# A change to a kernel

A Trainium2 kernel in Tile for eight cores. Each change is traced through the code before it is run; then its result is given, and at the end why.

## The inputs

From the reference program:

~~~python
kernel_name = 'mk_decoder_preln_d1_seqx_r8_658dee'
~~~

The reference program's inputs, by name, type and shape, before any split over the cores:

~~~text
x: bfloat16 [2, 512, 128]
ctx_768: bfloat16 [2, 32, 96]
L0_attn_W_attn: bfloat16 [128, 384]
L0_attn_b_attn: bfloat16 [384]
L0_attn_W_proj: bfloat16 [128, 128]
L0_attn_b_proj: bfloat16 [128]
L0_xattn_Wq: bfloat16 [128, 1024]
L0_xattn_Wk: bfloat16 [96, 1024]
L0_xattn_Wv: bfloat16 [96, 1024]
L0_xattn_Wo: bfloat16 [1024, 128]
L0_xattn_bo: bfloat16 [128]
L0_ffn_router_w: bfloat16 [8, 128]
L0_ffn_gate_w: bfloat16 [8, 352, 128]
L0_ffn_up_w: bfloat16 [8, 352, 128]
L0_ffn_down_w: bfloat16 [8, 128, 352]
~~~

## The kernel

This version passes the check below.

~~~python
import math
from concourse import mybir
import concourse.bass as bass
F32 = mybir.dt.float32
F32R = mybir.dt.float32r
F16 = mybir.dt.float16
BF = mybir.dt.bfloat16
U32 = mybir.dt.uint32
ACT = mybir.ActivationFunctionType
ALU = mybir.AluOpType
AX = mybir.AxisListType
EPS = 1e-5
RS8 = 8.0 ** -0.5
def input_shard_spec():
    eight = ("core_a", "core_b", "hbm")
    four = ("core_b", "hbm")
    return {
        "x": ("core_a", None, None),
        "ctx_768": ("core_a", None, None),
        "L0_xattn_Wq": (None, four),
        "L0_xattn_Wk": (None, four),
        "L0_xattn_Wv": (None, four),
        "L0_xattn_Wo": (four, None),
        "L0_ffn_gate_w": (eight, None, None),
        "L0_ffn_up_w": (eight, None, None),
        "L0_ffn_down_w": (eight, None, None),
    }
def kernel(tc, ins, outs):
    nc = tc.nc
    E = mybir.EngineType
    with tc.sbuf_pool(name="sb", bufs=1) as sb, tc.psum_pool(name="psM", bufs=3) as psM, \
            tc.psum_pool(name="psW", bufs=1) as psW:
        with tc.manual_schedule(engines={E.PE, E.DVE, E.Activation, E.Pool, E.SP}):
            body(tc, nc, ins, outs[0], sb, psM, psW)
def body(tc, nc, ins, out, sb, psM, psW):
    V, S, G, T = nc.vector, nc.scalar, nc.gpsimd, nc.tensor
    D = nc.sync
    x = ins["x"][0]
    groups = [list(range(8))]
    WT = 1088
    AB = 272
    def t(name, shape, dt):
        return sb.tile(shape, dt, name=name)
    def pm(shape, dt, name):
        return psM.tile(shape, dt, name=name, tag="m")
    wqkv = t("wqkv", [128, 384], BF)
    D.dma_start(out=wqkv[:], in_=ins["L0_attn_W_attn"][:, :])
    xk = t("xk", [128, 4, 128], BF)
    for a in range(2):
        D.dma_start(out=xk[:, 2 * a:2 * a + 2, :],
                    in_=x[256 * a:256 * a + 256, :].rearrange("(k p) d -> p k d", k=2))
    pid_a = S.partition_id()
    xo = t("xo", [128, 1, 128], BF)
    S.dma_start(out=xo[:], in_=x.rearrange("(p j) d -> p j d", j=4)[:, bass.ds(pid_a % 4, 1), :])
    S.preload_act_table_set("natural_log_exp_and_others")
    brow = t("brow", [1, 640], BF)
    D.dma_start(out=brow[:, 0:384], in_=ins["L0_attn_b_attn"][None, :])
    ctx = t("ctx", [32, 96], BF)
    D.dma_start(out=ctx[:], in_=ins["ctx_768"][0])
    rw = t("rw", [8, 128], BF)
    D.dma_start(out=rw[:], in_=ins["L0_ffn_router_w"][:, :])
    cwq = t("cwq", [128, 256], BF)
    D.dma_start(out=cwq[:], in_=ins["L0_xattn_Wq"][:, :])
    gn = t("gn", [88, 4, 128], BF)
    un = t("un", [88, 4, 128], BF)
    dn = t("dn", [128, 352], BF)
    D.dma_start(out=gn[:], in_=ins["L0_ffn_gate_w"][0].rearrange("(c p) h -> p c h", c=4))
    D.dma_start(out=un[:], in_=ins["L0_ffn_up_w"][0].rearrange("(c p) h -> p c h", c=4))
    cwk = t("cwk", [96, 256], BF)
    D.dma_start(out=cwk[:], in_=ins["L0_xattn_Wk"][:, :])
    cwv = t("cwv", [96, 256], BF)
    D.dma_start(out=cwv[:], in_=ins["L0_xattn_Wv"][:, :])
    cwo = t("cwo", [128, 2, 128], BF)
    D.dma_start(out=cwo[:], in_=ins["L0_xattn_Wo"].rearrange("(c p) f -> p c f", c=2))
    D.dma_start(out=dn[:], in_=ins["L0_ffn_down_w"][0])
    wp = t("wp", [128, 128], BF)
    D.dma_start(out=wp[:], in_=ins["L0_attn_W_proj"][:, :])
    D.dma_start(out=brow[:, 384:512], in_=ins["L0_attn_b_proj"][None, :])
    D.dma_start(out=brow[:, 512:640], in_=ins["L0_xattn_bo"][None, :])
    bq, bv, bp, bo = brow[:, 0:128], brow[:, 256:384], brow[:, 384:512], brow[:, 512:640]
    idf = t("idf", [128, 128], F32)
    G.memset(idf[:], 0.0)
    G.affine_select(out=idf[:], in_=idf[:], compare_op=ALU.not_equal, fill=1.0, base=0,
                    pattern=[[-1, 128]], channel_multiplier=1)
    m3 = t("m3", [128, 4, 4], F32)
    G.memset(m3[:], 1.0)
    G.affine_select(out=m3[:], in_=m3[:], compare_op=ALU.is_ge, fill=0.0, base=0,
                    pattern=[[-8, 4], [-32, 4]], channel_multiplier=1)
    G.affine_select(out=m3[:], in_=m3[:], compare_op=ALU.is_ge, fill=0.0, base=7,
                    pattern=[[8, 4], [32, 4]], channel_multiplier=-1)
    mall = t("mall", [128, 4, 32], BF)
    G.memset(mall[:], 1.0)
    G.affine_select(out=mall[:], in_=mall[:], compare_op=ALU.is_ge, fill=0.0, base=0,
                    pattern=[[1, 4], [4, 32]], channel_multiplier=-1)
    iot = t("iot", [128, 8], F32)
    G.iota(iot[:], pattern=[[1, 8]], base=0, channel_multiplier=0, allow_small_or_imprecise_dtypes=True)
    kvd = t("kvd", [128, 4, 64], F16)
    G.memset(kvd[:], 0.0)
    wt = t("wt", [128, WT], BF)
    G.memset(wt[96:128, 960:1088], 0.0)
    pid_g = G.partition_id()
    mj = t("mj", [128, 1, 32], BF)
    G.tensor_copy(mj[:], mall[:, bass.ds(pid_g % 4, 1), :])
    zb = t("zb", [128, 512], BF)
    V.memset(zb[:], 0.0)
    cst = t("cst", [128, 2], F32)
    V.memset(cst[:, 0:1], EPS)
    V.memset(cst[:, 1:2], math.log(RS8))
    eps, lrs = cst[:, 0:1], cst[:, 1:2]
    onesr = t("onesr", [1, 128], BF)
    V.memset(onesr[:], 1.0)
    idb = t("idb", [128, 128], BF)
    idh = t("idh", [128, 128], F16)
    idr = t("idr", [128, 128], F32R)
    cm = t("cm", [128, 128], BF)
    V.tensor_copy(idb[:], idf[:])
    V.tensor_scalar(out=cm[:], in0=idf[:], scalar1=-1.0 / 128, scalar2=None, op0=ALU.add)
    P = [t(f"P{kb}", [128, 16, 128], BF) for kb in range(4)]
    V.memset(P[1][:, :, 0:32], 0.0)
    msk = t("msk", [128, 4], F32)
    V.tensor_reduce(out=msk[:], in_=m3[:], op=ALU.add, axis=AX.X)
    V.tensor_copy(idr[:], idf[:])
    V.tensor_copy(idh[:], idf[:])
    vh = t("vh", [128, 4, 16, 9], F16)
    V.memset(vh[:, :, :, 8:9], 1.0)
    G.memset(P[2][:, :, 0:64], 0.0)
    G.memset(P[3][:, :, 0:96], 0.0)
    wb = psW.tile([128, 512], F32, name="wb")
    def warm(n):
        for _ in range(n):
            T.matmul(wb[:], lhsT=zb[:, 0:128], rhs=zb[:], start=True, stop=True)
    st = t("st", [128, 5, 6], F32)
    mv = t("mv", [128, 5, 2], F32)
    lnv = t("lnv", [128, 5], F32)
    rsq = t("rsq", [128, 1], F32)
    rk8 = t("rk8", [128, 4], F32)
    rk = t("rk", [128, 4], F32)
    xT = t("xT", [128, 512], F32R)
    xoT = t("xoT", [128, 128], F32R)
    wc = t("wc", [128, 384], F32R)
    kT = t("kT", [128, 512], F32R)
    qr = t("qr", [128, 128], F32R)
    qz = t("qz", [128, 4, 128], F32R)
    pw0 = pm([128, 256], F32, "pw0")
    pw1 = pm([128, 128], F32, "pw1")
    pxo = pm([128, 128], BF, "pxo")
    with tc.psum_pool(name="psE", bufs=4) as psE:
        def pe(shape, dt, name):
            return psE.tile(shape, dt, name=name, tag="e")
        warm(4)
        T.matmul(pw0[:], lhsT=cm[:], rhs=wqkv[:, 128:384], start=True, stop=True)
        T.matmul(pw1[:], lhsT=cm[:], rhs=wqkv[:, 0:128], start=True, stop=True)
        V.tensor_copy(wc[:, 128:256], pw0[:, 0:128])
        pxt = [pe([128, 2, 128], BF, f"pxt{a}") for a in range(2)]
        for a in range(2):
            for b in range(2):
                T.transpose(pxt[a][:, b, :], xk[:, 2 * a + b, :], idb[:])
        T.transpose(pxo[:], xo[:, 0, :], idb[:])
        S.copy(xT[:, 0:256], pxt[0][:].rearrange("p a b -> p (a b)"))
        S.copy(wc[:, 0:128], pw1[:])
        S.copy(xT[:, 256:512], pxt[1][:].rearrange("p a b -> p (a b)"))
        S.copy(xoT[:], pxo[:])
        V.bn_stats(st[:, 0, :], xk[:, 0, :])
        V.bn_stats(st[:, 1, :], xk[:, 1, :])
        V.bn_stats(st[:, 4, :], xo[:, 0, :])
        V.bn_stats(st[:, 2, :], xk[:, 2, :])
        V.bn_aggr(mv[:, 4, :], st[:, 4, :])
        V.bn_stats(st[:, 3, :], xk[:, 3, :])
        S.activation(out=lnv[:, 4:5], in_=mv[:, 4, 1:2], func=ACT.Ln, bias=eps)
        S.activation(out=rsq[:], in_=lnv[:, 4:5], func=ACT.Exp, scale=-0.5)
        for kb in range(4):
            V.bn_aggr(mv[:, kb, :], st[:, kb, :])
        pk = [pe([128, 256], F32, f"pk{a}") for a in range(2)]
        T.matmul(pk[0][:], lhsT=wc[:, 128:256], rhs=xT[:, 0:256], start=True, stop=True)
        pqr = pm([128, 128], F32, "pqr")
        T.matmul(pk[1][:], lhsT=wc[:, 128:256], rhs=xT[:, 256:512], start=True, stop=True)
        T.matmul(pqr[:], lhsT=xoT[:], rhs=wc[:, 0:128], start=True, stop=True)
        S.copy(kT[:, 0:256], pk[0][:])
        V.tensor_scalar(out=qr[:], in0=pqr[:], scalar1=rsq[:], scalar2=None, op0=ALU.mult)
        pq = [pe([128, 1, 128], F32, f"pq{a}") for a in range(2)]
        for a in range(2):
            T.matmul(pq[a][:, 0, :], lhsT=bq, rhs=onesr[:], start=True, stop=False)
        for a in range(2):
            T.matmul(pq[a][:, 0, :], lhsT=qr[:], rhs=idr[:], start=False, stop=True)
        S.activation(out=lnv[:, 0:4], in_=mv[:, 0:4, 1], func=ACT.Ln, bias=eps)
        S.activation(out=rk8[:], in_=lnv[:, 0:4], func=ACT.Exp, scale=-0.5, bias=lrs)
        V.tensor_tensor(out=qz[:, 0:2, :], in0=pq[0][:].to_broadcast([128, 2, 128]),
                        in1=msk[:, 0:2].rearrange("p (c o) -> p c o", o=1).to_broadcast([128, 2, 128]), op=ALU.mult)
        for c in (2, 3):
            S.activation(out=qz[:, c, :], in_=pq[1][:, 0, :], func=ACT.Copy, scale=msk[:, c:c + 1])
        V.tensor_copy(kT[:, 256:512], pk[1][:])
        S.activation(out=rk[:], in_=lnv[:, 0:4], func=ACT.Exp, scale=-0.5)
        V.tensor_copy(wc[:, 256:384], pw0[:, 128:256])
    ctT = t("ctT", [96, 32], BF)
    cqt = t("cqt", [128, 2, 128], F16)
    rwt = t("rwt", [128, 8], BF)
    rc = t("rc", [128, 8], F32)
    bT = t("bT", [128, 128], F32)
    ab = t("ab", [128, AB], F16)
    bvc = t("bvc", [128, 1], BF)
    boc = t("boc", [128, 1], F32)
    aba = t("aba", [128, 8, AB], F16)
    abo = t("abo", [128, 4, AB], F16)
    wta = t("wta", [128, 8, WT], BF)
    every = t("every", [128, 8, 128], BF)
    def acc(o, lhsT, rhs, start=False):
        T.matmul(o, lhsT=lhsT, rhs=rhs, start=start, stop=False, skip_group_check=True)
    def scores(kb, a):
        nq = 128 - 32 * kb
        ss = psS.tile([128, 2, 512], F32, name=f"ss{kb}{a}", tag="S")
        for r in range(2):
            rr = slice(64 * a + 32 * r, 64 * a + 32 * r + 32)
            T.matmul(ss[:, r, 0:4 * nq], lhsT=kT[rr, 128 * kb:128 * kb + 128], rhs=qz[rr, :, 32 * kb:128],
                     start=True, stop=True)
        S.activation(out=P[kb][:, 8 * a:8 * a + 8, 32 * kb:128].rearrange("p (r c) q -> p r c q", r=2),
                     in_=ss[:, :, 0:4 * nq].rearrange("p r (c q) -> p r c q", c=4), func=ACT.Exp,
                     scale=rk8[:, kb:kb + 1])
    def diag(kb, a, E):
        dg = P[kb][:, 8 * a:8 * a + 8, 32 * kb:32 * kb + 32]
        E.tensor_tensor(out=dg, in0=dg, in1=mj[:].to_broadcast([128, 8, 32]), op=ALU.mult)
    def av(kb, a, first, last):
        for h in range(8 * a, 8 * a + 8):
            T.matmul(pav[:, h, :], lhsT=P[kb][:, h, :], rhs=vh[:, kb, h, :],
                     start=first and h == 0, stop=last, skip_group_check=True)
    seq = [(kb, a) for kb in (1, 0, 2, 3) for a in range(2)]
    with tc.psum_pool(name="psS", bufs=2) as psS:
        scores(*seq[0])
        diag(*seq[0], G)
        scores(*seq[1])
        diag(*seq[1], G)
        pv = pm([128, 4, 16, 8], F32, "pv")
        for kb in range(4):
            T.matmul(pv[:, kb].rearrange("p h d -> p (h d)"), lhsT=xT[:, 128 * kb:128 * kb + 128],
                     rhs=wc[:, 256:384], start=True, stop=True)
        V.tensor_tensor(out=vh[:, :, :, 0:8], in0=pv[:],
                        in1=rk[:].rearrange("p (k a b) -> p k a b", a=1, b=1).to_broadcast([128, 4, 16, 8]),
                        op=ALU.mult)
        pct = pm([128, 40], BF, "pct")
        T.transpose(pct[0:96, 0:32], ctx[:], idb[0:32, 0:32])
        T.transpose(pct[:, 32:40], rw[:], idb[0:8, 0:8])
        V.tensor_copy(ctT[:], pct[0:96, 0:32])
        V.tensor_copy(rwt[:], pct[:, 32:40])
        scores(*seq[2])
        diag(*seq[2], G)
        pqt = pm([128, 2, 128], F32, "pqt")
        for c in range(2):
            T.matmul(pqt[:, c, :], lhsT=cwq[:, 128 * c:128 * c + 128], rhs=cm[:], start=True, stop=True)
        V.tensor_copy(cqt[:], pqt[:])
        pgu = pm([128, 704], BF, "pgu")
        for c in range(4):
            T.transpose(pgu[:, 88 * c:88 * c + 88], gn[:, c, :], idb[0:88, 0:88])
        for c in range(4):
            T.transpose(pgu[:, 352 + 88 * c:440 + 88 * c], un[:, c, :], idb[0:88, 0:88])
        V.tensor_copy(wt[:, 0:704], pgu[:])
        scores(*seq[3])
        diag(*seq[3], G)
        pav = pm([128, 16, 9], F32, "pav")
        av(*seq[0], True, False)
        pkv = pm([128, 4, 32], F32, "pkv")
        for c in range(2):
            T.matmul(pkv[:, c, :], lhsT=cwk[:, 128 * c:128 * c + 128], rhs=ctT[:], start=True, stop=True)
            T.matmul(pkv[:, 2 + c, :], lhsT=cwv[:, 128 * c:128 * c + 128], rhs=ctT[:], start=True, stop=True)
        V.tensor_copy(kvd[0:64, :, 0:32], pkv[0:64, :, :])
        V.tensor_copy(kvd[64:128, :, 32:64], pkv[64:128, :, :])
        scores(*seq[4])
        av(*seq[1], False, False)
        diag(*seq[4], V)
        pab = pm([128, 3, 128], F32, "pab")
        for c in range(2):
            T.matmul(pab[:, 2, 64 * c:64 * c + 64], lhsT=cwo[:, c, :], rhs=kvd[:, 2 + c, :], start=True, stop=True)
        for c in range(2):
            T.matmul(pab[:, 0, 64 * c:64 * c + 64], lhsT=cqt[:, c, :], rhs=kvd[:, c, :], start=True, stop=True)
        for c in range(2):
            T.matmul(pab[64 * c:64 * c + 64, 1, :], lhsT=kvd[:, 2 + c, :], rhs=cwo[:, c, :], start=True, stop=True)
        V.tensor_copy(bT[:], pab[:, 2, :])
        V.tensor_scalar(out=ab[:, 0:128], in0=pab[:, 0, :], scalar1=0.125, scalar2=None, op0=ALU.mult)
        V.tensor_copy(ab[:, 128:256], pab[:, 1, :])
        pcol = pm([128, 10], F32, "pcol")
        T.matmul(pcol[:, 0:8], lhsT=cm[:], rhs=rwt[:], start=True, stop=True)
        T.matmul(pcol[:, 8:9], lhsT=bv, rhs=onesr[:, 0:1], start=True, stop=True)
        T.matmul(pcol[:, 9:10], lhsT=bo, rhs=onesr[:, 0:1], start=True, stop=True)
        V.tensor_copy(rc[:], pcol[:, 0:8])
        scores(*seq[5])
        diag(*seq[5], V)
        V.tensor_copy(bvc[:], pcol[:, 8:9])
        V.tensor_copy(boc[:], pcol[:, 9:10])
        bvb = bvc[:].to_broadcast([128, 128])
        av(*seq[2], False, False)
        pbr = pm([128, 8], F32, "pbr")
        T.matmul(pbr[:], lhsT=bT[:], rhs=rc[:], start=True, stop=True)
        V.tensor_copy(ab[:, 256:264], pbr[:])
        V.tensor_tensor(out=ab[:, 264:272], in0=pbr[:], in1=ab[:, 256:264], op=ALU.subtract)
        scores(*seq[6])
        pdn = pm([128, 3, 128], BF, "pdn")
        for c, n in ((0, 128), (1, 128), (2, 96)):
            T.transpose(pdn[0:n, c, :], dn[:, 128 * c:128 * c + n], idb[:])
        V.tensor_copy(wt[:, 704:960], pdn[:, 0:2, :].rearrange("p a b -> p (a b)"))
        V.tensor_copy(wt[0:96, 960:1088], pdn[0:96, 2, :])
        diag(*seq[6], V)
        scores(*seq[7])
        diag(*seq[7], V)
        av(*seq[3], False, False)
        av(*seq[4], False, False)
        av(*seq[5], False, False)
    with tc.collective(replica_groups=groups, shared_outs=[aba[:], wta[:], every[:]], sems=3) as cc, \
            tc.psum_pool(name="psT", bufs=4) as psT:
        s0, s1, s2 = cc.sems
        cc.remote_dma_broadcast_einops(aba[:], ab[:], remote_sem=s0, repeat="R p f -> S p R f")
        cc.remote_dma_broadcast_einops(wta[:], wt[:], remote_sem=s1, repeat="R p f -> S p R f")
        cc.wait_inc(s0, 16, acquire=[aba[:]])
        cc.wait_inc(s1, 16, acquire=[wta[:]])
        G.tensor_copy(abo[:], aba[:, bass.ds((pid_g // 4) * 4, 4), :])
        def pT(shape, dt, name):
            return psT.tile(shape, dt, name=name, tag="t")
        px = pm([128, 128], F32, "px")
        pxT = pm([128, 128], F32, "pxT")
        acc(px[:], onesr[:], bp, True)
        acc(px[:], bvb, wp[:])
        acc(px[:], idb[:], xo[:, 0, :])
        acc(pxT[:], bp, onesr[:], True)
        acc(pxT[:], wp[:], bvb)
        acc(pxT[:], xo[:, 0, :], idb[:])
        av(*seq[6], False, True)
        av(*seq[7], False, True)
        rl = t("rl", [128, 16, 1], F32)
        V.reciprocal(rl[:], pav[:, :, 8:9])
        af = t("af", [128, 16, 8], F16)
        V.tensor_tensor(out=af[:], in0=pav[:, :, 0:8], in1=rl[:].to_broadcast([128, 16, 8]), op=ALU.mult)
        pat = pT([128, 128], F16, "pat")
        T.transpose(pat[:], af[:].rearrange("p h d -> p (h d)"), idh[:])
        aT = t("aT", [128, 128], F16)
        V.tensor_copy(aT[:], pat[:])
        acc(px[:], aT[:], wp[:])
        acc(pxT[:], wp[:], aT[:])
        def stats(n):
            s6 = t(f"s6{n}", [128, 6], F32)
            m2 = t(f"m2{n}", [128, 2], F32)
            V.bn_stats(s6[:], px[:])
            V.bn_aggr(m2[:], s6[:])
            return m2
        def rstd(n, m2):
            l = t(f"l{n}", [128, 1], F32)
            r = t(f"r{n}", [128, 1], F32)
            S.activation(out=l[:], in_=m2[:, 1:2], func=ACT.Ln, bias=eps)
            S.activation(out=r[:], in_=l[:], func=ACT.Exp, scale=-0.5)
            return r
        x1t = t("x1t", [128, 128], F16)
        S.copy(x1t[:], pxT[:])
        rs2 = rstd(2, stats(2))
        psc = [pT([128, 256], F32, f"psc{a}") for a in range(2)]
        for a in range(2):
            T.matmul(psc[a][:], lhsT=x1t[:], rhs=abo[:, 2 * a:2 * a + 2, 0:128], start=True, stop=True)
        x1f = t("x1f", [128, 128], F32)
        V.tensor_scalar(out=x1f[:], in0=pxT[:], scalar1=boc[:], scalar2=None, op0=ALU.add)
        plg = pm([128, 8], F32, "plg")
        acc(plg[:], x1f[:], rc[:], True)
        acc(px[:], onesr[:], bo)
        acc(pxT[:], bo, onesr[:])
        warm(3)
        cp = t("cp", [128, 16, 32], F32)
        cs = t("cs", [128, 16, 1], F32)
        cr = t("cr", [128, 16, 1], F32)
        cpn = t("cpn", [128, 16, 32], F16)
        for a in range(2):
            hh_ = slice(8 * a, 8 * a + 8)
            S.activation(out=cp[:, hh_, :], in_=psc[a][:].rearrange("p (h k) -> p h k", k=32), func=ACT.Exp,
                         scale=rs2[:])
            V.tensor_reduce(out=cs[:, hh_, :], in_=cp[:, hh_, :], op=ALU.add, axis=AX.X)
            V.reciprocal(cr[:, hh_, :], cs[:, hh_, :])
            (G if a == 0 else V).tensor_tensor(out=cpn[:, hh_, :], in0=cp[:, hh_, :],
                                               in1=cr[:, hh_, :].to_broadcast([128, 8, 32]), op=ALU.mult)
        pt = t("pt", [128, 4, 128], F16)
        for a in range(2):
            ppt = pT([128, 2, 128], F16, f"ppt{a}")
            for c in range(2):
                T.transpose(ppt[:, c, :], cpn[:, 8 * a + 4 * c:8 * a + 4 * c + 4, :].rearrange("p h k -> p (h k)"),
                            idh[:])
            if a == 0:
                S.copy(pt[:, 0:2, :], ppt[:])
            else:
                V.tensor_copy(pt[:, 2:4, :], ppt[:])
        for cs_ in ((0, 1), (2, 3)):
            for c in cs_:
                acc(plg[:], pt[:, c, :], abo[:, c, 256:264])
                acc(plg[:], pt[:, c, :], abo[:, c, 264:272])
            for c in cs_:
                acc(px[:], pt[:, c, :], abo[:, c, 128:256])
            for c in cs_:
                acc(pxT[:], abo[:, c, 128:256], pt[:, c, :])
        warm(3)
        mx8 = t("mx8", [128, 8], F32)
        ix8 = t("ix8", [128, 8], U32)
        ixf = t("ixf", [128, 1], F32)
        mnr = t("mnr", [128, 1], F16)
        em = t("em", [128, 8], F32)
        emr = t("emr", [128, 8], F16)
        x3 = t("x3", [128, 1, 128], F16)
        V.max(mx8[:], plg[:])
        m3s = stats(3)
        V.tensor_scalar(out=mnr[:], in0=m3s[:, 0:1], scalar1=-1.0, scalar2=None, op0=ALU.mult)
        rs3 = rstd(3, m3s)
        V.max_index(ix8[:], mx8[:], plg[:])
        acc(pxT[:], mnr[:].to_broadcast([128, 128]), idh[:])
        S.copy(x3[:, 0, :], pxT[:])
        V.tensor_copy(ixf[:], ix8[:, 0:1])
        V.tensor_scalar(out=emr[:], in0=iot[:], scalar1=ixf[:], scalar2=rs3[:], op0=ALU.is_equal, op1=ALU.mult)
        V.tensor_scalar(out=em[:], in0=iot[:], scalar1=ixf[:], scalar2=None, op0=ALU.is_equal)
        xe = t("xe", [128, 8, 128], F16)
        pmk = [pT([128, n, 128], F32, f"pmk{i}") for i, n in enumerate((2, 2, 4))]
        for i, e0 in enumerate((0, 2, 4)):
            for e in range(e0, (2, 4, 8)[i]):
                T.matmul(pmk[i][:, e - e0, :], lhsT=emr[:, e:e + 1].to_broadcast([128, 128]), rhs=idh[:],
                         start=True, stop=True)
        mks = t("mks", [128, 4, 128], F16)
        S.copy(mks[:], pmk[2][:])
        S.preload_act_table(ACT.Silu)
        for a in range(2):
            V.tensor_tensor(out=xe[:, 2 * a:2 * a + 2, :], in0=pmk[a][:],
                            in1=x3[:].to_broadcast([128, 2, 128]), op=ALU.mult)
        V.tensor_tensor(out=xe[:, 4:8, :], in0=mks[:], in1=x3[:].to_broadcast([128, 4, 128]), op=ALU.mult)
        pg = pm([128, 3, 128], F32, "pg")
        pu = pm([128, 3, 128], F32, "pu")
        for e in range(8):
            for k, pp in ((0, pg), (1, pu)):
                for c in range(3):
                    o = 352 * k + 128 * c
                    T.matmul(pp[:, c, :], lhsT=wta[:, e, o:o + 128], rhs=xe[:, e, :],
                             start=(e == 0 and c == 0), stop=(e == 7), skip_group_check=True)
        hs = t("hs", [128, 3, 128], F32)
        hh = t("hh", [128, 3, 128], BF)
        for c in range(3):
            S.activation(out=hs[:, c, :], in_=pg[:, c, :], func=ACT.Silu)
            V.tensor_tensor(out=hh[:, c, :], in0=pu[:, c, :], in1=hs[:, c, :], op=ALU.mult)
        py = [pT([128, n, 128], F32, f"py{i}") for i, n in enumerate((4, 2, 2))]
        for i, (e, n) in enumerate(((0, 4), (4, 2), (6, 2))):
            for c in range(3):
                T.matmul(py[i][:], lhsT=hh[:, c, :], rhs=wta[:, e:e + n, 704 + 128 * c:832 + 128 * c],
                         start=c == 0, stop=c == 2)
        ym = t("ym", [128, 8, 128], BF)
        emb = em[:].rearrange("p (e o) -> p e o", o=1)
        V.tensor_tensor(out=ym[:, 0:4, :], in0=py[0][:], in1=emb[:, 0:4, :].to_broadcast([128, 4, 128]), op=ALU.mult)
        for e in (4, 5):
            S.activation(out=ym[:, e, :], in_=py[1][:, e - 4, :], func=ACT.Copy, scale=em[:, e:e + 1])
        V.tensor_tensor(out=ym[:, 6:8, :], in0=py[2][:], in1=emb[:, 6:8, :].to_broadcast([128, 2, 128]), op=ALU.mult)
        for e in range(8):
            T.matmul(px[:], lhsT=idb[:], rhs=ym[:, e, :], start=False, stop=e == 7, skip_group_check=True)
        mine = t("mine", [128, 128], BF)
        V.tensor_copy(mine[:], px[:])
        cc.remote_dma_broadcast_einops(every[:], mine[:], remote_sem=s2, repeat="R p f -> S p R f")
        cc.wait_inc(s2, 16, acquire=[every[:]])
    D.dma_start(out=out.rearrange("b (p r) f -> p b (r f)", r=4),
                in_=every[:].rearrange("p (b r) f -> p b (r f)", b=2))
~~~

## The check

Each version is built for the chip and then run in the instruction-level simulator with its race detector on. The run must end, and the outputs must be finite and agree with the reference within bounds. A version can fail by a data race, a semaphore race, a deadlock, NaN or inf, wrong values, a read of memory that it has not written, or a refusal by the build. The simulator fills memory that was never written with NaN and refuses most reads of bytes that still belong to an earlier tile. Tile gives a tile its slot at its first write; tiles of one tag take their slots in the order in which the code first writes them, while other ready work may be reordered; a deadlock over slots is found when the kernel is built.

## Change 1, to the kernel above

~~~diff
--- before.py
+++ after.py
@@ -46,32 +46,31 @@
     wqkv = t("wqkv", [128, 384], BF)
     D.dma_start(out=wqkv[:], in_=ins["L0_attn_W_attn"][:, :])
     xk = t("xk", [128, 4, 128], BF)
-    for a in range(2):
-        D.dma_start(out=xk[:, 2 * a:2 * a + 2, :],
-                    in_=x[256 * a:256 * a + 256, :].rearrange("(k p) d -> p k d", k=2))
+    D.dma_start(out=xk[:, 0:2, :], in_=x[0:256, :].rearrange("(k p) d -> p k d", k=2))
     pid_a = S.partition_id()
     xo = t("xo", [128, 1, 128], BF)
     S.dma_start(out=xo[:], in_=x.rearrange("(p j) d -> p j d", j=4)[:, bass.ds(pid_a % 4, 1), :])
+    S.dma_start(out=xk[:, 2:4, :], in_=x[256:512, :].rearrange("(k p) d -> p k d", k=2))
     S.preload_act_table_set("natural_log_exp_and_others")
+    ctx = t("ctx", [32, 96], BF)
+    D.dma_start(out=ctx[:], in_=ins["ctx_768"][0])
     brow = t("brow", [1, 640], BF)
     D.dma_start(out=brow[:, 0:384], in_=ins["L0_attn_b_attn"][None, :])
-    ctx = t("ctx", [32, 96], BF)
-    D.dma_start(out=ctx[:], in_=ins["ctx_768"][0])
     rw = t("rw", [8, 128], BF)
     D.dma_start(out=rw[:], in_=ins["L0_ffn_router_w"][:, :])
     cwq = t("cwq", [128, 256], BF)
     D.dma_start(out=cwq[:], in_=ins["L0_xattn_Wq"][:, :])
-    gn = t("gn", [88, 4, 128], BF)
-    un = t("un", [88, 4, 128], BF)
-    dn = t("dn", [128, 352], BF)
-    D.dma_start(out=gn[:], in_=ins["L0_ffn_gate_w"][0].rearrange("(c p) h -> p c h", c=4))
-    D.dma_start(out=un[:], in_=ins["L0_ffn_up_w"][0].rearrange("(c p) h -> p c h", c=4))
     cwk = t("cwk", [96, 256], BF)
     D.dma_start(out=cwk[:], in_=ins["L0_xattn_Wk"][:, :])
     cwv = t("cwv", [96, 256], BF)
     D.dma_start(out=cwv[:], in_=ins["L0_xattn_Wv"][:, :])
     cwo = t("cwo", [128, 2, 128], BF)
     D.dma_start(out=cwo[:], in_=ins["L0_xattn_Wo"].rearrange("(c p) f -> p c f", c=2))
+    gn = t("gn", [88, 4, 128], BF)
+    un = t("un", [88, 4, 128], BF)
+    dn = t("dn", [128, 352], BF)
+    D.dma_start(out=gn[:], in_=ins["L0_ffn_gate_w"][0].rearrange("(c p) h -> p c h", c=4))
+    D.dma_start(out=un[:], in_=ins["L0_ffn_up_w"][0].rearrange("(c p) h -> p c h", c=4))
     D.dma_start(out=dn[:], in_=ins["L0_ffn_down_w"][0])
     wp = t("wp", [128, 128], BF)
     D.dma_start(out=wp[:], in_=ins["L0_attn_W_proj"][:, :])
@@ -125,10 +124,10 @@
     V.memset(vh[:, :, :, 8:9], 1.0)
     G.memset(P[2][:, :, 0:64], 0.0)
     G.memset(P[3][:, :, 0:96], 0.0)
-    wb = psW.tile([128, 512], F32, name="wb")
-    def warm(n):
+    wb = psW.tile([128, 512], F32, name="wb", tag="wb")
+    def warm(n, w=512):
         for _ in range(n):
-            T.matmul(wb[:], lhsT=zb[:, 0:128], rhs=zb[:], start=True, stop=True)
+            T.matmul(wb[:, 0:w], lhsT=zb[:, 0:128], rhs=zb[:, 0:w], start=True, stop=True)
     st = t("st", [128, 5, 6], F32)
     mv = t("mv", [128, 5, 2], F32)
     lnv = t("lnv", [128, 5], F32)
@@ -151,45 +150,48 @@
         T.matmul(pw0[:], lhsT=cm[:], rhs=wqkv[:, 128:384], start=True, stop=True)
         T.matmul(pw1[:], lhsT=cm[:], rhs=wqkv[:, 0:128], start=True, stop=True)
         V.tensor_copy(wc[:, 128:256], pw0[:, 0:128])
+        V.tensor_copy(wc[:, 0:128], pw1[:])
         pxt = [pe([128, 2, 128], BF, f"pxt{a}") for a in range(2)]
-        for a in range(2):
-            for b in range(2):
-                T.transpose(pxt[a][:, b, :], xk[:, 2 * a + b, :], idb[:])
+        warm(1, 128)
+        for b in range(2):
+            T.transpose(pxt[0][:, b, :], xk[:, b, :], idb[:])
         T.transpose(pxo[:], xo[:, 0, :], idb[:])
         S.copy(xT[:, 0:256], pxt[0][:].rearrange("p a b -> p (a b)"))
-        S.copy(wc[:, 0:128], pw1[:])
-        S.copy(xT[:, 256:512], pxt[1][:].rearrange("p a b -> p (a b)"))
         S.copy(xoT[:], pxo[:])
+        warm(1, 256)
+        V.bn_stats(st[:, 4, :], xo[:, 0, :])
         V.bn_stats(st[:, 0, :], xk[:, 0, :])
+        V.bn_aggr(mv[:, 4, :], st[:, 4, :])
         V.bn_stats(st[:, 1, :], xk[:, 1, :])
-        V.bn_stats(st[:, 4, :], xo[:, 0, :])
         V.bn_stats(st[:, 2, :], xk[:, 2, :])
-        V.bn_aggr(mv[:, 4, :], st[:, 4, :])
         V.bn_stats(st[:, 3, :], xk[:, 3, :])
         S.activation(out=lnv[:, 4:5], in_=mv[:, 4, 1:2], func=ACT.Ln, bias=eps)
         S.activation(out=rsq[:], in_=lnv[:, 4:5], func=ACT.Exp, scale=-0.5)
-        for kb in range(4):
-            V.bn_aggr(mv[:, kb, :], st[:, kb, :])
         pk = [pe([128, 256], F32, f"pk{a}") for a in range(2)]
         T.matmul(pk[0][:], lhsT=wc[:, 128:256], rhs=xT[:, 0:256], start=True, stop=True)
         pqr = pm([128, 128], F32, "pqr")
-        T.matmul(pk[1][:], lhsT=wc[:, 128:256], rhs=xT[:, 256:512], start=True, stop=True)
         T.matmul(pqr[:], lhsT=xoT[:], rhs=wc[:, 0:128], start=True, stop=True)
+        for b in range(2):
+            T.transpose(pxt[1][:, b, :], xk[:, 2 + b, :], idb[:])
         S.copy(kT[:, 0:256], pk[0][:])
+        S.copy(xT[:, 256:512], pxt[1][:].rearrange("p a b -> p (a b)"))
         V.tensor_scalar(out=qr[:], in0=pqr[:], scalar1=rsq[:], scalar2=None, op0=ALU.mult)
         pq = [pe([128, 1, 128], F32, f"pq{a}") for a in range(2)]
         for a in range(2):
             T.matmul(pq[a][:, 0, :], lhsT=bq, rhs=onesr[:], start=True, stop=False)
+        warm(1)
         for a in range(2):
             T.matmul(pq[a][:, 0, :], lhsT=qr[:], rhs=idr[:], start=False, stop=True)
+        T.matmul(pk[1][:], lhsT=wc[:, 128:256], rhs=xT[:, 256:512], start=True, stop=True)
+        for kb in range(4):
+            V.bn_aggr(mv[:, kb, :], st[:, kb, :])
         S.activation(out=lnv[:, 0:4], in_=mv[:, 0:4, 1], func=ACT.Ln, bias=eps)
+        V.tensor_tensor(out=qz[:, 0:3, :], in0=pq[0][:].to_broadcast([128, 3, 128]),
+                        in1=msk[:, 0:3].rearrange("p (c o) -> p c o", o=1).to_broadcast([128, 3, 128]), op=ALU.mult)
+        S.activation(out=qz[:, 3, :], in_=pq[1][:, 0, :], func=ACT.Copy, scale=msk[:, 3:4])
         S.activation(out=rk8[:], in_=lnv[:, 0:4], func=ACT.Exp, scale=-0.5, bias=lrs)
-        V.tensor_tensor(out=qz[:, 0:2, :], in0=pq[0][:].to_broadcast([128, 2, 128]),
-                        in1=msk[:, 0:2].rearrange("p (c o) -> p c o", o=1).to_broadcast([128, 2, 128]), op=ALU.mult)
-        for c in (2, 3):
-            S.activation(out=qz[:, c, :], in_=pq[1][:, 0, :], func=ACT.Copy, scale=msk[:, c:c + 1])
+        S.activation(out=rk[:], in_=lnv[:, 0:4], func=ACT.Exp, scale=-0.5)
         V.tensor_copy(kT[:, 256:512], pk[1][:])
-        S.activation(out=rk[:], in_=lnv[:, 0:4], func=ACT.Exp, scale=-0.5)
         V.tensor_copy(wc[:, 256:384], pw0[:, 128:256])
     ctT = t("ctT", [96, 32], BF)
     cqt = t("cqt", [128, 2, 128], F16)
@@ -223,11 +225,16 @@
             T.matmul(pav[:, h, :], lhsT=P[kb][:, h, :], rhs=vh[:, kb, h, :],
                      start=first and h == 0, stop=last, skip_group_check=True)
     seq = [(kb, a) for kb in (1, 0, 2, 3) for a in range(2)]
-    with tc.psum_pool(name="psS", bufs=2) as psS:
+    with tc.psum_pool(name="psS", bufs=2, reuse_waits="tile") as psS:
         scores(*seq[0])
         diag(*seq[0], G)
         scores(*seq[1])
         diag(*seq[1], G)
+        pct = pm([128, 40], BF, "pct")
+        T.transpose(pct[0:96, 0:32], ctx[:], idb[0:32, 0:32])
+        T.transpose(pct[:, 32:40], rw[:], idb[0:8, 0:8])
+        V.tensor_copy(ctT[:], pct[0:96, 0:32])
+        V.tensor_copy(rwt[:], pct[:, 32:40])
         pv = pm([128, 4, 16, 8], F32, "pv")
         for kb in range(4):
             T.matmul(pv[:, kb].rearrange("p h d -> p (h d)"), lhsT=xT[:, 128 * kb:128 * kb + 128],
@@ -235,36 +242,23 @@
         V.tensor_tensor(out=vh[:, :, :, 0:8], in0=pv[:],
                         in1=rk[:].rearrange("p (k a b) -> p k a b", a=1, b=1).to_broadcast([128, 4, 16, 8]),
                         op=ALU.mult)
-        pct = pm([128, 40], BF, "pct")
-        T.transpose(pct[0:96, 0:32], ctx[:], idb[0:32, 0:32])
-        T.transpose(pct[:, 32:40], rw[:], idb[0:8, 0:8])
-        V.tensor_copy(ctT[:], pct[0:96, 0:32])
-        V.tensor_copy(rwt[:], pct[:, 32:40])
-        scores(*seq[2])
-        diag(*seq[2], G)
         pqt = pm([128, 2, 128], F32, "pqt")
         for c in range(2):
             T.matmul(pqt[:, c, :], lhsT=cwq[:, 128 * c:128 * c + 128], rhs=cm[:], start=True, stop=True)
         V.tensor_copy(cqt[:], pqt[:])
-        pgu = pm([128, 704], BF, "pgu")
-        for c in range(4):
-            T.transpose(pgu[:, 88 * c:88 * c + 88], gn[:, c, :], idb[0:88, 0:88])
-        for c in range(4):
-            T.transpose(pgu[:, 352 + 88 * c:440 + 88 * c], un[:, c, :], idb[0:88, 0:88])
-        V.tensor_copy(wt[:, 0:704], pgu[:])
-        scores(*seq[3])
-        diag(*seq[3], G)
-        pav = pm([128, 16, 9], F32, "pav")
-        av(*seq[0], True, False)
+        scores(*seq[2])
+        diag(*seq[2], G)
         pkv = pm([128, 4, 32], F32, "pkv")
         for c in range(2):
             T.matmul(pkv[:, c, :], lhsT=cwk[:, 128 * c:128 * c + 128], rhs=ctT[:], start=True, stop=True)
             T.matmul(pkv[:, 2 + c, :], lhsT=cwv[:, 128 * c:128 * c + 128], rhs=ctT[:], start=True, stop=True)
         V.tensor_copy(kvd[0:64, :, 0:32], pkv[0:64, :, :])
         V.tensor_copy(kvd[64:128, :, 32:64], pkv[64:128, :, :])
-        scores(*seq[4])
-        av(*seq[1], False, False)
-        diag(*seq[4], V)
+        warm(1)
+        scores(*seq[3])
+        diag(*seq[3], G)
+        pav = pm([128, 16, 9], F32, "pav")
+        av(*seq[0], True, False)
         pab = pm([128, 3, 128], F32, "pab")
         for c in range(2):
             T.matmul(pab[:, 2, 64 * c:64 * c + 64], lhsT=cwo[:, c, :], rhs=kvd[:, 2 + c, :], start=True, stop=True)
@@ -280,30 +274,41 @@
         T.matmul(pcol[:, 8:9], lhsT=bv, rhs=onesr[:, 0:1], start=True, stop=True)
         T.matmul(pcol[:, 9:10], lhsT=bo, rhs=onesr[:, 0:1], start=True, stop=True)
         V.tensor_copy(rc[:], pcol[:, 0:8])
-        scores(*seq[5])
-        diag(*seq[5], V)
         V.tensor_copy(bvc[:], pcol[:, 8:9])
         V.tensor_copy(boc[:], pcol[:, 9:10])
         bvb = bvc[:].to_broadcast([128, 128])
-        av(*seq[2], False, False)
+        scores(*seq[4])
+        av(*seq[1], False, False)
         pbr = pm([128, 8], F32, "pbr")
         T.matmul(pbr[:], lhsT=bT[:], rhs=rc[:], start=True, stop=True)
         V.tensor_copy(ab[:, 256:264], pbr[:])
         V.tensor_tensor(out=ab[:, 264:272], in0=pbr[:], in1=ab[:, 256:264], op=ALU.subtract)
+        diag(*seq[4], V)
+        scores(*seq[5])
+        diag(*seq[5], V)
+        av(*seq[2], False, False)
+        pgu = pm([128, 704], BF, "pgu")
+        for c in range(4):
+            T.transpose(pgu[:, 88 * c:88 * c + 88], gn[:, c, :], idb[0:88, 0:88])
+        for c in range(4):
+            T.transpose(pgu[:, 352 + 88 * c:440 + 88 * c], un[:, c, :], idb[0:88, 0:88])
+        V.tensor_copy(wt[:, 0:704], pgu[:])
         scores(*seq[6])
+        av(*seq[3], False, False)
         pdn = pm([128, 3, 128], BF, "pdn")
         for c, n in ((0, 128), (1, 128), (2, 96)):
             T.transpose(pdn[0:n, c, :], dn[:, 128 * c:128 * c + n], idb[:])
+        diag(*seq[6], V)
         V.tensor_copy(wt[:, 704:960], pdn[:, 0:2, :].rearrange("p a b -> p (a b)"))
         V.tensor_copy(wt[0:96, 960:1088], pdn[0:96, 2, :])
-        diag(*seq[6], V)
         scores(*seq[7])
         diag(*seq[7], V)
-        av(*seq[3], False, False)
         av(*seq[4], False, False)
         av(*seq[5], False, False)
+        av(*seq[6], False, True)
+        av(*seq[7], False, True)
     with tc.collective(replica_groups=groups, shared_outs=[aba[:], wta[:], every[:]], sems=3) as cc, \
-            tc.psum_pool(name="psT", bufs=4) as psT:
+            tc.psum_pool(name="psT", bufs=4, reuse_waits="tile") as psT:
         s0, s1, s2 = cc.sems
         cc.remote_dma_broadcast_einops(aba[:], ab[:], remote_sem=s0, repeat="R p f -> S p R f")
         cc.remote_dma_broadcast_einops(wta[:], wt[:], remote_sem=s1, repeat="R p f -> S p R f")
@@ -320,8 +325,6 @@
         acc(pxT[:], bp, onesr[:], True)
         acc(pxT[:], wp[:], bvb)
         acc(pxT[:], xo[:, 0, :], idb[:])
-        av(*seq[6], False, True)
-        av(*seq[7], False, True)
         rl = t("rl", [128, 16, 1], F32)
         V.reciprocal(rl[:], pav[:, :, 8:9])
         af = t("af", [128, 16, 8], F16)
@@ -361,14 +364,17 @@
         cs = t("cs", [128, 16, 1], F32)
         cr = t("cr", [128, 16, 1], F32)
         cpn = t("cpn", [128, 16, 32], F16)
-        for a in range(2):
-            hh_ = slice(8 * a, 8 * a + 8)
-            S.activation(out=cp[:, hh_, :], in_=psc[a][:].rearrange("p (h k) -> p h k", k=32), func=ACT.Exp,
+        hv = [slice(0, 8), slice(8, 16)]
+        for a in range(2):
+            S.activation(out=cp[:, hv[a], :], in_=psc[a][:].rearrange("p (h k) -> p h k", k=32), func=ACT.Exp,
                          scale=rs2[:])
-            V.tensor_reduce(out=cs[:, hh_, :], in_=cp[:, hh_, :], op=ALU.add, axis=AX.X)
-            V.reciprocal(cr[:, hh_, :], cs[:, hh_, :])
-            (G if a == 0 else V).tensor_tensor(out=cpn[:, hh_, :], in0=cp[:, hh_, :],
-                                               in1=cr[:, hh_, :].to_broadcast([128, 8, 32]), op=ALU.mult)
+        for a in range(2):
+            V.tensor_reduce(out=cs[:, hv[a], :], in_=cp[:, hv[a], :], op=ALU.add, axis=AX.X)
+        for a in range(2):
+            V.reciprocal(cr[:, hv[a], :], cs[:, hv[a], :])
+        for a in range(2):
+            V.tensor_tensor(out=cpn[:, hv[a], :], in0=cp[:, hv[a], :], in1=cr[:, hv[a], :].to_broadcast([128, 8, 32]),
+                            op=ALU.mult)
         pt = t("pt", [128, 4, 128], F16)
         for a in range(2):
             ppt = pT([128, 2, 128], F16, f"ppt{a}")
@@ -396,13 +402,13 @@
         emr = t("emr", [128, 8], F16)
         x3 = t("x3", [128, 1, 128], F16)
         V.max(mx8[:], plg[:])
+        V.max_index(ix8[:], mx8[:], plg[:])
         m3s = stats(3)
+        V.tensor_copy(ixf[:], ix8[:, 0:1])
         V.tensor_scalar(out=mnr[:], in0=m3s[:, 0:1], scalar1=-1.0, scalar2=None, op0=ALU.mult)
         rs3 = rstd(3, m3s)
-        V.max_index(ix8[:], mx8[:], plg[:])
         acc(pxT[:], mnr[:].to_broadcast([128, 128]), idh[:])
         S.copy(x3[:, 0, :], pxT[:])
-        V.tensor_copy(ixf[:], ix8[:, 0:1])
         V.tensor_scalar(out=emr[:], in0=iot[:], scalar1=ixf[:], scalar2=rs3[:], op0=ALU.is_equal, op1=ALU.mult)
         V.tensor_scalar(out=em[:], in0=iot[:], scalar1=ixf[:], scalar2=None, op0=ALU.is_equal)
         xe = t("xe", [128, 8, 128], F16)
@@ -419,31 +425,39 @@
                             in1=x3[:].to_broadcast([128, 2, 128]), op=ALU.mult)
         V.tensor_tensor(out=xe[:, 4:8, :], in0=mks[:], in1=x3[:].to_broadcast([128, 4, 128]), op=ALU.mult)
         pg = pm([128, 3, 128], F32, "pg")
-        pu = pm([128, 3, 128], F32, "pu")
-        for e in range(8):
-            for k, pp in ((0, pg), (1, pu)):
-                for c in range(3):
-                    o = 352 * k + 128 * c
-                    T.matmul(pp[:, c, :], lhsT=wta[:, e, o:o + 128], rhs=xe[:, e, :],
-                             start=(e == 0 and c == 0), stop=(e == 7), skip_group_check=True)
+        pu = [psW.tile([128, 512], F32, name="pu0", tag="wb"), pm([128, 512], F32, "pu1"), pT([128, 512], F32, "pu2")]
+        py = [pT([128, n, 128], F32, f"py{i}") for i, n in enumerate((4, 3, 1))]
         hs = t("hs", [128, 3, 128], F32)
         hh = t("hh", [128, 3, 128], BF)
+        def up(c):
+            for e in range(8):
+                T.matmul(pu[c][:, 0:128], lhsT=wta[:, e, 352 + 128 * c:480 + 128 * c], rhs=xe[:, e, :],
+                         start=e == 0, stop=e == 7)
+        def down(c):
+            for i, (e, n) in enumerate(((0, 4), (4, 3), (7, 1))):
+                T.matmul(py[i][:], lhsT=hh[:, c, :], rhs=wta[:, e:e + n, 704 + 128 * c:832 + 128 * c],
+                         start=c == 0, stop=c == 2)
+        for e in range(8):
+            for c in range(3):
+                T.matmul(pg[:, c, :], lhsT=wta[:, e, 128 * c:128 * c + 128], rhs=xe[:, e, :],
+                         start=(e == 0 and c == 0), stop=(e == 7), skip_group_check=True)
+        up(0)
         for c in range(3):
             S.activation(out=hs[:, c, :], in_=pg[:, c, :], func=ACT.Silu)
-            V.tensor_tensor(out=hh[:, c, :], in0=pu[:, c, :], in1=hs[:, c, :], op=ALU.mult)
-        py = [pT([128, n, 128], F32, f"py{i}") for i, n in enumerate((4, 2, 2))]
-        for i, (e, n) in enumerate(((0, 4), (4, 2), (6, 2))):
-            for c in range(3):
-                T.matmul(py[i][:], lhsT=hh[:, c, :], rhs=wta[:, e:e + n, 704 + 128 * c:832 + 128 * c],
-                         start=c == 0, stop=c == 2)
+            V.tensor_tensor(out=hh[:, c, :], in0=pu[c][:, 0:128], in1=hs[:, c, :], op=ALU.mult)
+        up(1)
+        down(0)
+        up(2)
+        down(1)
+        down(2)
         ym = t("ym", [128, 8, 128], BF)
         emb = em[:].rearrange("p (e o) -> p e o", o=1)
         V.tensor_tensor(out=ym[:, 0:4, :], in0=py[0][:], in1=emb[:, 0:4, :].to_broadcast([128, 4, 128]), op=ALU.mult)
-        for e in (4, 5):
+        for e in (4, 5, 6):
             S.activation(out=ym[:, e, :], in_=py[1][:, e - 4, :], func=ACT.Copy, scale=em[:, e:e + 1])
-        V.tensor_tensor(out=ym[:, 6:8, :], in0=py[2][:], in1=emb[:, 6:8, :].to_broadcast([128, 2, 128]), op=ALU.mult)
-        for e in range(8):
-            T.matmul(px[:], lhsT=idb[:], rhs=ym[:, e, :], start=False, stop=e == 7, skip_group_check=True)
+        V.tensor_scalar(out=ym[:, 7, :], in0=py[2][:, 0, :], scalar1=em[:, 7:8], scalar2=None, op0=ALU.mult)
+        for e in (4, 0, 1, 2, 3, 5, 7, 6):
+            T.matmul(px[:], lhsT=idb[:], rhs=ym[:, e, :], start=False, stop=e == 6, skip_group_check=True)
         mine = t("mine", [128, 128], BF)
         V.tensor_copy(mine[:], px[:])
         cc.remote_dma_broadcast_einops(every[:], mine[:], remote_sem=s2, repeat="R p f -> S p R f")
~~~

### Trace

1. The diff, in order.
 - Loads: the second half of `xk` moves to the `S` queue; `ctx`, `brow`, `gn`, `un`, `dn` and others are reordered.
 - `wb` gets tag "wb"; `warm` gets a width.
 - psE block: `wc[:, 0:128]` is copied by V; the `pxt[1]` transposes and the `pk[1]` matmul move later; `bn_stats`/`bn_aggr` are reordered; `qz` is split 3+1.
 - psS block: `reuse_waits="tile"`; `pct`, `pqt`, `pkv`, `pab`, `pgu`, `pdn` are reordered; all `av` calls move inside.
 - psT: `reuse_waits="tile"`; the softmax is split into loops, all on V; `max_index` moves earlier.
 - FFN: `pu` becomes three full-bank tiles (psW tag "wb", psM, psT); `py` widths become 4,3,1; helpers `up` and `down` are added, with a new call order.
 - Tail: `ym` is split 4/3/1; the final sum order changes.

2. Loads. `xk[:, 0:2, :]` is written by D and `xk[:, 2:4, :]` by S, from rows 0..255 and 256..511. These are disjoint halves of the same shape as before. Every load still stands before the first read of its tile: `ctx` before `pct`, `gn` and `un` before `pgu`, `dn` before `pdn`. This closes.

3. `warm(1, 128)` writes `wb[:, 0:128]` from `zb[:, 0:128]`. `zb` is memset over 512 columns and nothing reads `wb`. `wb` is one bank of 512 fp32. Closed.

4. PSUM banks: psM 3, psW 1, psE 4 make 8. psS has 2 tiles of [128,2,512] F32, two banks each, so 3+1+4 = 8. psT has 4, so 8 again. The new [128,512] F32 tiles are exactly one 2 KiB bank each. No growth.

5. psE slots. Do the moved writes block? First writes go `pxt0`, `pk0`, `pxt1`, `pq0`: four slots. `pq1` needs one back: `S.copy(xT[:, 0:256], ...)` frees `pxt0`, and `S.copy(kT[:, 0:256], pk[0][:])` frees `pk0`. Neither depends on `pq1`. `pk1`, the sixth, needs another: `pk0`, or `pxt1` after `S.copy(xT[:, 256:512], ...)`. That copy waits only for transposes that stand before `pq0` on the tensor queue. No cycle.

6. psE order. The `pqr` matmul needs `xoT` (S) and `wc[:, 0:128]` (V, early). `qr` needs `pqr` and `rsq`; `rsq` comes from `mv[:, 4, :]`, whose `bn_stats` now stands first on V. The four `bn_aggr` stand after `qr`, before `lnv[:, 0:4]` reads them. `qz[:, 0:3, :]` reads `pq[0]` and `msk[:, 0:3]`; `qz[:, 3, :]` reads `pq[1]` and `msk[:, 3:4]`. All four c are covered, from separate banks. V has one tensor input in PSUM. `rk8` and `rk` are both written before `scores` and `vh`. Closed.

7. psS block. `pct` is copied to `ctT`, `rwt` before `pkv` and `pcol`. `cqt` and `kvd` precede `pab`. `bT` and `rc` precede `pbr`. `pav` holds one of the three "m" slots from `av(*seq[0], True, False)` on; the tiles around it (`pab`, `pcol`, `pbr`, `pgu`, `pdn`) are each evacuated by a V copy that follows their matmuls. `start` is true only for `first and h == 0`, in the first `av`; the other heads write their own columns after the bits are cleared. By the Trainium skill's PSUM page a `first_mm` clears the bank's bits, and here it is issued once. `diag(*seq[6], V)` and `diag(*seq[7], V)` stand before their `av`. Closed.

8. In the collective, `pav`, `px` and `pxT` fill the three "m" slots. `plg` needs one back; `af` is the last reader of `pav`, and feeds `aT`, which precedes `plg`. Closed. `reuse_waits` is an argument whose body is not printed; nothing rests on it here.

9. Softmax loops. `cp`, `cs`, `cr`, `cpn` for `hv[0]` and `hv[1]` are each written before they are read, on V in order after the S exponentials. `max_index` reads `mx8` and `plg` after `V.max` and still before `ixf`. Closed.

10. FFN slots. The "wb" slot: the last `warm(3)` precedes `up(0)`, so `pu[0]` can take it. In "m", `px` and `pg` live, `pxT` has been released by `x3`, and `plg` by `max_index`, so `pu[1]` has room. In "t", the `pmk` tiles are read by the `xe` products and `mks`; first writes then go `py0`, `py1`, `py2` in `down(0)` and `pu2` in `up(2)`: four slots. Space exists.

11. Who writes `pu[c]` before its read? The code order is `up(0)`, then
 `for c in range(3):` with `S.activation(out=hs[:, c, :], ...)` and `V.tensor_tensor(out=hh[:, c, :], in0=pu[c][:, 0:128], in1=hs[:, c, :], ...)`,
 then `up(1)`, `down(0)`, `up(2)`, `down(1)`, `down(2)`.
 Trip c=0: `pu[0][:, 0:128]` was written by eight matmuls in `up(0)`, e=0 with start and e=7 with stop. Good.
 Trip c=1: `pu[1][:, 0:128]` is read, but the only lines that write `pu[1]` are in `up(1)`, which is called after the loop. At this read the tile has no writer.
 Trip c=2: `pu[2]` is read, and its only writer, `up(2)`, comes later still.

12. Could tracking turn this into a wait on the later matmul? Dependencies come from a tile's access history as instructions are recorded. A read recorded first gives the later write a write-after-read edge: `up(1)` would wait for the V read, not the reverse. V's order also follows the code under `manual_schedule`. The read therefore comes first on every schedule.

13. Could the bytes be valid anyway? `pu[1]` is a new `pm` tile and `pu[2]` a new `pT` tile. A slot is given at the first write, so at the read neither has one of its own. Whatever bank is behind them holds an earlier "m" or "t" tile, or nothing. No earlier write carries the name `pu1` or `pu2`. In the previous version every `pu` matmul stood before the `hh` loop; that ordering is what the change loses. The read has no legal source.

14. The rest. `down(c)` reads `hh[:, c, :]`, and `py` takes start at c=0 and stop at c=2, with widths 512, 384 and 128 columns. `ym` covers 0..3, 4..6 and 7. The final order (4, 0, 1, 2, 3, 5, 7, 6) names all eight once, stop at 6. These are sound. A deadlock is not formed either: `up(1)` waits at most for the V read, which waits only for `hs`.

15. Weighing. Everything outside the FFN closes. The fault in step 11 is certain on every schedule: `hh[:, 1, :]` is computed from `pu[1]` before any matmul writes it, and `hh[:, 2, :]` likewise from `pu[2]`. The check refuses these VectorE reads of unwritten or foreign bytes, so the fault is met before any wrong value reaches the output. The expected failure is the read of `pu[1]` at trip c=1, possibly reported as early as the build, since the tile has no slot yet.

Verdict before the run: it reads memory that it has not written, or goes out of bounds (chance of passing: 3 in 100).

### Result

The version read memory that it had not written, or went out of bounds.

~~~text
concourse.bass_interp.WorkerFailure: Worker process crashed during simulation: 1 (exit code 1), 2 (exit code 1), 4 (exit code 1), 5 (exit code 1), 6 (exit code 1), 7 (exit code 1), 8 (exit code 1)
Worker 1 raised RuntimeError: Attempt to read data for psum tensor pu1_577 (id: 43) accessed memory that's potentially conflicting with
- pxT_454 (line 45, id: 31)
(The other workers' errors are in this exception's `raised`, and on stderr.)
~~~

## Trying a fix

Step 11 found it: worker 1 names `pu1_577` (id 43), read at trip c=1 before `up(1)`. Its bytes still belong to `pxT_454` (id 31, line 45), as step 13 allows. Each `up(c)` must precede its `hh` product; interleaving keeps the intended tensor order and covers `pu[2]` too.

~~~diff
--- before.py
+++ after.py
@@ -442,12 +442,10 @@
                 T.matmul(pg[:, c, :], lhsT=wta[:, e, 128 * c:128 * c + 128], rhs=xe[:, e, :],
                          start=(e == 0 and c == 0), stop=(e == 7), skip_group_check=True)
-        up(0)
         for c in range(3):
+            up(c)
             S.activation(out=hs[:, c, :], in_=pg[:, c, :], func=ACT.Silu)
             V.tensor_tensor(out=hh[:, c, :], in0=pu[c][:, 0:128], in1=hs[:, c, :], op=ALU.mult)
-        up(1)
-        down(0)
-        up(2)
-        down(1)
+            if c > 0:
+                down(c - 1)
         down(2)
         ym = t("ym", [128, 8, 128], BF)
~~~

Each `pu[c]` is now written before its read, while the tensor queue keeps up(0), up(1), down(0), up(2), down(1), down(2). The three `py` tiles and `pu2` fill four "t" slots once the `pmk` tiles are read; `pu1` takes a released "m" slot, so no cycle forms. The simulation had already reached this block. What remains is a fault hidden in the tail or in the unprinted `reuse_waits`, which makes passing likely but not certain. Chance of passing: 90 in 100.

The patched version passed the check.

The run confirms that the interleaved loop passes the whole check; it was not run on a chip. The patch cures the fault: each `up(c)` now stands before the product that reads its tile. It gives up nothing that the change set out to do, since the tensor queue keeps up(0), up(1), down(0), up(2), down(1), down(2). No run tested the order for `pu[2]` alone, and no other printed place needs mending.

## Why change 1 failed

The deciding rule is in the check's text and in the access tracking that step 12 describes: a tile gets its slot at its first write, and an access is ordered after the conflicting accesses to its bytes that were recorded earlier. A read recorded before its producer waits for no producer. Before the change every `pu` matmul stood ahead of the `hh` loop, which protected these reads.

A chip would be harmed as well: by the code, no matmul has put the up projection into those banks when VectorE reads them, so `hh[:, 1, :]` and `hh[:, 2, :]` would be wrong (not run).

The trace in hindsight. Steps 11 and 13 decided it, and both hold. Step 12's argument from access tracking agrees with the runs, though they do not test it alone.

Step 1's "all on V" is too wide: the softmax exponentials stay on `S`, as step 9 says. Step 6's "first on V" holds only among the `bn_stats` calls: the copies to `wc[:, 128:256]` and `wc[:, 0:128]` stand ahead of it on V. Step 15 allowed for a report "as early as the build", but the failure came during simulation. None of these touches the cause.

Step 8 left the body of `reuse_waits` unseen. The patched version keeps the argument in both pools and passes.

To carry over. When a loop that reads per-chunk tiles, in PSUM or SBUF, is split from the code that fills them, list for each trip the call that writes that trip's tile and check it is recorded before the read.
